# A change to a kernel

A Trainium2 kernel in Tile for eight cores. Each change is traced through the code before it is run; then its result is given, and at the end why.

## The inputs

From the reference program:

~~~python
kernel_name = 'mk_adj_resnorm_d2_adj_r2_6a0649'
~~~

The reference program's inputs, by name, type and shape, before any split over the cores:

~~~text
x: bfloat16 [2048, 256]
adj: bfloat16 [2048, 2048]
L1_gnn_W_sa: bfloat16 [256, 256]
L1_gnn_a_sa: bfloat16 [1, 512]
L1_gnn_W_gcnb: bfloat16 [256, 256]
L1_gnn_b_gcnb: bfloat16 [256]
L1_gnn_Wa: bfloat16 [1, 512]
L1_gnn_ba: bfloat16 [1]
L1_gnn_Wb: bfloat16 [1, 512]
L1_gnn_bb: bfloat16 [1]
~~~

## The kernel

This version passes the check below.

~~~python
from concourse import bass, mybir
from concourse.libnrt import PhysicalAddress, get_dma_mask_from_physical, logical_to_physical_core_id
F32 = mybir.dt.float32
BF16 = mybir.dt.bfloat16
ALU = mybir.AluOpType
ACT = mybir.ActivationFunctionType
ENG = mybir.EngineType
PSUM = bass.MemoryType.PSUM
GROUPS = [list(range(8))]
BIG = 1e30
D = 256
PIECES = ((0, 0, 64), (0, 64, 128), (1, 0, 64), (1, 64, 128))
def input_shard_spec():
    return {"adj": (("core_a", "core_b", "hbm"), None)}
def kernel(tc, ins, outs):
    nc = tc.nc
    x, adj = ins["x"], ins["adj"]
    W_sa, a_sa = ins["L1_gnn_W_sa"], ins["L1_gnn_a_sa"]
    W_g, b_g = ins["L1_gnn_W_gcnb"], ins["L1_gnn_b_gcnb"]
    Wa, ba, Wb, bb = ins["L1_gnn_Wa"], ins["L1_gnn_ba"], ins["L1_gnn_Wb"], ins["L1_gnn_bb"]
    out = outs[0]
    V, S, G, T = nc.vector, nc.scalar, nc.gpsimd, nc.tensor
    AX = mybir.AxisListType.X
    with tc.tile_pool(name="c", bufs=1) as cp, tc.tile_pool(name="w", bufs=2) as wp, tc.tile_pool(
        name="ps", bufs=1, space=PSUM
    ) as pp, tc.manual_schedule(engines={ENG.PE, ENG.DVE, ENG.Activation, ENG.SP, ENG.Pool}):
        a0c = [cp.tile([128, 512], BF16, name=f"a0c{c}") for c in range(4)]
        a1h = [cp.tile([128, 1024], BF16, name=f"a1h{c}") for c in range(2)]
        a_nat = [[a[:] for a in a0c], [a1h[c // 2][:, (c % 2) * 512 : (c % 2 + 1) * 512] for c in range(4)]]
        m_nat = [[cp.tile([128, 512], BF16, name=f"m_nat{t}{c}") for c in range(4)] for t in range(2)]
        x_sb = [cp.tile([128, 4, 257], BF16, name=f"x_sb{c}") for c in range(4)]
        x_loc = cp.tile([128, 2, D], BF16, name="x_loc")
        wsa = cp.tile([128, 2, D], BF16, name="wsa")
        wsaT = cp.tile([128, 2, D], BF16, name="wsaT")
        wg = cp.tile([128, 2, 258], BF16, name="wg")
        wr2 = cp.tile([128, 2, 2], BF16, name="wr2")
        bg_row = cp.tile([1, 258], BF16, name="bg_row")
        a_row = cp.tile([1, 512], BF16, name="a_row")
        a_rep = cp.tile([128, 4, 128], BF16, name="a_rep")
        ones_m = cp.tile([128, 128], BF16, name="ones_m")
        ident = cp.tile([128, 128], BF16, name="ident")
        eps = cp.tile([128, 2], F32, name="eps")
        NH = cp.tile([128, 1], F32, name="NH")
        warm = cp.tile([128, 512], BF16, name="warm")
        dummy = cp.tile([128, 1], F32, name="dummy")
        at = cp.tile([128, 16, 256], BF16, name="at")
        nt = cp.tile([128, 16, 256], BF16, name="nt")
        edge = cp.tile([128, 16, 256], BF16, name="edge")
        eraw = cp.tile([128, 4, 2, 256], BF16, name="eraw")
        sl_sb = cp.tile([128, 256], F32, name="sl_sb")
        et = cp.tile([128, 16, 256], BF16, name="et")
        x1p = [cp.tile([128, 258], BF16, name=f"x1p{t}") for t in range(2)]
        x1a = [cp.tile([128, 8, 130], BF16, name=f"x1a{t}") for t in range(2)]
        x1b = [cp.tile([128, 8, 128], BF16, name=f"x1b{t}") for t in range(2)]
        x1t = cp.tile([128, 2, 256], BF16, name="x1t")
        sr = [cp.tile([128, 8, 1], F32, name=f"sr{t}") for t in range(2)]
        msr = [cp.tile([128, 3, 8], F32, name=f"msr{t}") for t in range(2)]
        kmul = cp.tile([128, 3, 8], F32, name="kmul")
        th = cp.tile([128, 2, 2], F32, name="th")
        sg = cp.tile([128, 2, 2], F32, name="sg")
        isg = cp.tile([128, 2], F32, name="isg")
        den = cp.tile([128, 2], F32, name="den")
        ca = cp.tile([128, 2], F32, name="ca")
        wl_rep = cp.tile([128, 2, 128], BF16, name="wl_rep")
        pe = cp.tile([128, 2], F32, name="pe")
        uA = cp.tile([128, 2, 256], BF16, name="uA")
        hp = [cp.tile([128, 258], BF16, name=f"hp{t}") for t in range(2)]
        hg = [cp.tile([128, 8, 258], BF16, name=f"hg{t}") for t in range(2)]
        o_loc = [cp.tile([128, D], BF16, name=f"o_loc{t}") for t in range(2)]
        og = [cp.tile([128, 8, D], BF16, name=f"og{t}") for t in range(2)]
        V.memset(warm[:], 0.0)
        for c in range(4):
            V.memset(x_sb[c][:, :, 256:257], 1.0)
        V.memset(eps[:], 1e-5)
        V.memset(NH[:], -0.5)
        for i, v in enumerate((-1.0, 1.0 / 0.99, -0.01)):
            V.memset(kmul[:, i, :], v)
        for t in range(2):
            V.memset(hp[t][:, 256:258], 1.0)
        V.memset(og[1][:], 0.0)
        xv = x.rearrange("(c q p) d -> c p q d", p=128, q=4)
        def load_a0(eng, c):
            eng.dma_start(a_nat[0][c], adj[0:128, c * 512 : (c + 1) * 512])
        def load_a1(eng, c):
            eng.dma_start(a1h[c][:], adj[128:256, c * 1024 : (c + 1) * 1024])
        def load_x(eng, c):
            eng.dma_start(x_sb[c][:, :, 0:256], xv[c])
        load_a0(nc.sync, 0)
        load_a0(S, 2)
        load_a0(nc.sync, 1)
        load_a0(S, 3)
        S.activation(dummy[:], eps[:, 0:1], ACT.Sqrt)
        load_a1(nc.sync, 0)
        load_a1(nc.sync, 1)
        load_x(nc.sync, 0)
        load_x(nc.sync, 1)
        nc.sync.dma_start(wsa[:], W_sa.rearrange("(k p) d -> p k d", p=128))
        load_x(nc.sync, 2)
        load_x(nc.sync, 3)
        pid = nc.sync.partition_id()
        nc.sync.dma_start(x_loc[:], x[bass.ds(pid * 256, 256), :].rearrange("(t p) d -> p t d", t=2))
        G.dma_start(a_row[:], a_sa[:, :])
        G.memset(ident[:], 1.0)
        G.affine_select(
            out=ident[:], in_=ident[:], pattern=[[1, 128]], compare_op=ALU.is_equal, fill=0.0, base=0,
            channel_multiplier=-1,
        )
        G.memset(ones_m[:], 1.0)
        G.memset(og[0][:], 0.0)
        coll = tc.collective(
            replica_groups=GROUPS,
            shared_outs=[x1a[0][:], x1b[0][:], x1a[1][:], x1b[1][:], hg[0][:], hg[1][:], og[0][:], og[1][:]], sems=10,
        )
        cc = coll.__enter__()
        nc.sync.dma_start(wg[:, :, 0:256], W_g.rearrange("(k p) d -> p k d", p=128))
        with nc.allow_non_contiguous_dma(reason="tiny"):
            for n, W in ((0, Wa), (1, Wb)):
                wv = W.rearrange("o (h k p) -> (o p) h k", p=128, k=2)
                nc.sync.dma_start(wg[:, :, 256 + n], wv[:, 0, :])
                nc.sync.dma_start(wr2[:, :, n], wv[:, 1, :])
            nc.sync.dma_start(bg_row[:, 0:256], b_g.rearrange("(o n) -> o n", o=1))
            nc.sync.dma_start(bg_row[:, 256:257], ba.rearrange("(o n) -> o n", o=1))
            nc.sync.dma_start(bg_row[:, 257:258], bb.rearrange("(o n) -> o n", o=1))
        def bank(name, n, dt=F32):
            return pp.tile([128, 512], dt, name=name, tag=f"b{n}")
        def warmup(n, w):
            for _ in range(n):
                T.matmul(w, warm[:, 0:128], warm[:, 0 : w.shape[-1]], start=True, stop=True, skip_group_check=True)
        trs, trs_at = {}, {}
        def a_tr(t, g, n, eng=S):
            tr = bank(f"tr{t}{g}", n)
            trs[t, g] = tr
            for q in range(4):
                T.matmul(
                    tr[:, q * 128 : (q + 1) * 128], a_nat[t][g][:, q * 128 : (q + 1) * 128], ident[:],
                    start=(q == 0), stop=(q == 3), skip_group_check=True,
                )
            js, sl = slice(4 * g, 4 * g + 4), slice(t * 128, (t + 1) * 128)
            trs_at[t, g] = lambda e: (e.copy if e is S else e.tensor_copy)(
                at[:, js, sl], tr[:].rearrange("p (q i) -> p q i", q=4)
            )
            if eng is not None:
                trs_at[t, g](eng)
        def m_tr(t, g, eng):
            tr = trs[t, g]
            for q in range(4):
                T.matmul(
                    tr[:, q * 128 : (q + 1) * 128], m_nat[t][g][:, q * 128 : (q + 1) * 128], dg[t][:],
                    start=False, stop=(q == 3), skip_group_check=True,
                )
            js, sl = slice(4 * g, 4 * g + 4), slice(t * 128, (t + 1) * 128)
            src = tr[:].rearrange("p (q i) -> p q i", q=4)
            if eng is S:
                S.copy(nt[:, js, sl], src)
            else:
                V.tensor_copy(nt[:, js, sl], src)
        def mm1(t, g):
            for q in range(4):
                j = 4 * g + q
                T.matmul(
                    acc[t][:, 0:257], nt[:, j, t * 128 : (t + 1) * 128], x_sb[g][:, q, :],
                    start=(j == 0), stop=(j == 15),
                )
        cn = [cp.tile([128, 4], F32, name=f"cn{t}") for t in range(2)]
        dg = [cp.tile([128, 128], BF16, name=f"dg{t}") for t in range(2)]
        rr = [cp.tile([128, 1], F32, name=f"rr{t}") for t in range(2)]
        def count(t, c):
            V.tensor_scalar(
                out=m_nat[t][c][:], in0=a_nat[t][c], scalar1=0.0, scalar2=0.0, op0=ALU.is_gt, op1=ALU.add,
                accum_out=cn[t][:, c : c + 1],
            )
        def ratio(t):
            cj = wp.tile([128, 4], F32, name="cj")
            cm = wp.tile([128, 1], F32, name="cm")
            V.tensor_scalar(
                out=cj[:], in0=cn[t][:], scalar1=2.5e-25, scalar2=0.0, op0=ALU.max, op1=ALU.add, accum_out=cm[:]
            )
            G.tensor_tensor(out=rr[t][:], in0=cm[:], in1=NH[:], op=ALU.pow)
        def diag(t):
            V.tensor_scalar(out=dg[t][:], in0=ident[:], scalar1=rr[t][:], scalar2=None, op0=ALU.mult)
        def big(t, g, eng=V):
            js, sl = slice(4 * g, 4 * g + 4), slice(t * 128, (t + 1) * 128)
            if g >= 2:
                eng.tensor_scalar(
                    out=edge[:, js, sl], in0=at[:, js, sl], scalar1=0.0, scalar2=None, op0=ALU.not_equal
                )
            else:
                eng.tensor_scalar(
                    out=edge[:, js, sl], in0=at[:, js, sl], scalar1=0.0, scalar2=BIG, op0=ALU.is_equal, op1=ALU.mult
                )
        def ln1(t, fill=()):
            fill = list(fill)
            w = wp.tile([128, D], F32, name="w")
            deg = acc[t][:, 256:257]
            V.scalar_tensor_tensor(
                out=w[:], in0=x_loc[:, t, :], scalar=deg, in1=acc[t][:, 0:256], op0=ALU.mult, op1=ALU.add
            )
            e2 = wp.tile([128, 1], F32, name="e2")
            V.tensor_scalar(out=e2[:], in0=deg, scalar1=deg, scalar2=1e-5, op0=ALU.mult, op1=ALU.mult)
            st = wp.tile([128, 6], F32, name="st")
            mv = wp.tile([128, 2], F32, name="mv")
            V.bn_stats(out=st[:], in_=w[:])
            if fill:
                fill.pop(0)()
            V.bn_aggr(out=mv[:], in_=st[:])
            sd = wp.tile([128, 1], F32, name="sd")
            S.activation(sd[:], mv[:, 1:2], ACT.Sqrt, bias=e2[:])
            dot = wp.tile([128, 1], F32, name="dot")
            junk = wp.tile([128, D], F32, name="junk")
            V.scalar_tensor_tensor(
                out=junk[:], in0=w[:], scalar=mv[:, 0:1], in1=mi[:, 0:256], op0=ALU.subtract, op1=ALU.mult,
                accum_out=dot[:],
            )
            rs = wp.tile([128, 1], F32, name="rs")
            V.reciprocal(rs[:], sd[:])
            def high():
                V.tensor_scalar(out=x1p[t][:, 0:1], in0=dot[:], scalar1=rs[:], scalar2=None, op0=ALU.mult)
            if t == 0:
                high()
            V.tensor_scalar(
                out=x1p[t][:, 2:258], in0=w[:], scalar1=mv[:, 0:1], scalar2=rs[:], op0=ALU.subtract, op1=ALU.mult
            )
            if t == 1:
                high()
            V.scalar_tensor_tensor(
                out=x1p[t][:, 1:2], in0=dot[:], scalar=rs[:], in1=x1p[t][:, 0:1], op0=ALU.mult, op1=ALU.subtract
            )
        incs = {}
        def send(s, dst, src):
            incs[s] = incs.get(s, 0) + cc.remote_dma_broadcast_einops(
                dst, src, remote_sem=cc.sems[s], repeat="R p f -> S p R f"
            )
        def left_a(t):
            sl = slice(t * 128, (t + 1) * 128)
            tx = bank("tx", 5 if t == 0 else 4, BF16)
            for k in range(2):
                T.transpose(tx[:, k * 128 : (k + 1) * 128], x1p[t][:, 2 + k * 128 : 130 + k * 128], ident[:])
            (S.copy if t == 0 else V.tensor_copy)(x1t[:, :, sl], tx[:, 0:256].rearrange("p (k i) -> p k i", k=2))
        def left_b(t):
            for k in range(2):
                T.matmul(
                    sl_ps[:, t * 128 : (t + 1) * 128], wl_rep[:, k, :], x1t[:, k, t * 128 : (t + 1) * 128],
                    start=(k == 0), stop=(k == 1), skip_group_check=True,
                )
        def left_c(t):
            S.copy(sl_sb[:, t * 128 : (t + 1) * 128], sl_ps[:, t * 128 : (t + 1) * 128])
        wps = bank("wps", 0)
        warmup(4, wps[:])
        warmup(1, wps[:, 0:128])
        arp = bank("arp", 0)
        for g in (0, 2, 1, 3):
            a_tr(0, g, 1 + g)
            count(0, g)
        ratio(0)
        for b in range(4):
            T.matmul(
                arp[:, b * 128 : (b + 1) * 128], a_row[0:1, b * 128 : (b + 1) * 128], ones_m[0:1, :],
                start=(b == 0), stop=(b == 3), skip_group_check=True,
            )
        S.copy(a_rep[:], arp[:].rearrange("p (q i) -> p q i", q=4))
        count(1, 0)
        diag(0)
        big(0, 0, G)
        a_tr(1, 0, 6, eng=None)
        a_tr(1, 1, 5, eng=None)
        count(1, 1)
        count(1, 2)
        a_tr(1, 2, 7, eng=None)
        m_tr(0, 0, S)
        m_tr(0, 1, V)
        m_tr(0, 2, S)
        m_tr(0, 3, S)
        count(1, 3)
        ratio(1)
        big(0, 1, G)
        acc = [bank("acc0", 0), None]
        mm1(0, 0)
        a_tr(1, 3, 1, eng=None)
        wtp = bank("wtp", 2, BF16)
        for b in range(2):
            for k in range(2):
                T.transpose(
                    wtp[:, (2 * b + k) * 128 : (2 * b + k + 1) * 128], wsa[:, k, b * 128 : (b + 1) * 128], ident[:]
                )
        trs_at[1, 0](V)
        diag(1)
        trs_at[1, 1](V)
        S.copy(wsaT[:], wtp[:].rearrange("p (b d) -> p b d", b=2))
        trs_at[1, 2](S)
        trs_at[1, 3](S)
        big(1, 0, G)
        mm1(0, 1)
        mm1(0, 2)
        big(0, 2)
        m_tr(1, 0, V)
        mm1(0, 3)
        mi = bank("mi", 3)
        for b in range(2):
            T.matmul(mi[:, 0:256], a_rep[:, 2 + b, :], wsaT[:, b, :], start=(b == 0), stop=(b == 1))
        m_tr(1, 1, S)
        m_tr(1, 2, S)
        ln1(0)
        m_tr(1, 3, S)
        big(0, 3)
        acc[1] = bank("acc1", 6)
        mm1(1, 0)
        mm1(1, 1)
        mm1(1, 2)
        mm1(1, 3)
        send(0, x1a[0][:], x1p[0][:, 0:130])
        send(1, x1b[0][:], x1p[0][:, 130:258])
        def project(t):
            ph = bank("ph", 2)
            for k in range(2):
                T.matmul(
                    ph[:, 0:256], x1t[:, k, t * 128 : (t + 1) * 128], wsa[:, k, :], start=(k == 0), stop=(k == 1)
                )
            S.copy(hp[t][:, 0:256], ph[:, 0:256])
            send(3 * t + 2, hg[t][:], hp[t][:])
        left_a(0)
        wlp = bank("wlp", 4)
        for k in range(2):
            for b in range(2):
                T.matmul(
                    wlp[:, k * 128 : (k + 1) * 128], wsaT[:, b, k * 128 : (k + 1) * 128], a_rep[:, b, :],
                    start=(b == 0), stop=(b == 1),
                )
        S.copy(wl_rep[:], wlp[:, 0:256].rearrange("p (k d) -> p k d", k=2))
        project(0)
        sl_ps = bank("sl_ps", 5)
        left_b(0)
        fbs = [bank("fb0", 1), bank("fb1", 7)]
        for t in range(2):
            T.matmul(fbs[t][:, 0:258], ones_m[0:1, :], bg_row[:], start=True, stop=False, skip_group_check=True)
        UA = bank("UA", 0)
        def xs(t, r, k):
            return x1a[t][:, r, 2:130] if k == 0 else x1b[t][:, r, :]
        def mma(t, k):
            for r in range(8):
                T.matmul(
                    UA[:, k * 256 : (k + 1) * 256], xs(t, r, k), at[:, 2 * r + t, :],
                    start=(t == 0 and r == 0 and k == 0), stop=(t == 1 and r == 7), skip_group_check=True,
                )
        opened = set()
        def mme(t, h, rs, stop=False):
            for r in rs:
                T.matmul(
                    UE[h][:, 0:257], et[:, 2 * r + t, h * 128 : (h + 1) * 128], hg[t][:, r, 0:257],
                    start=h not in opened, stop=stop and r == rs[-1], skip_group_check=True,
                )
                opened.add(h)
        def escale(t):
            G.tensor_tensor(out=sr[t][:], in0=x1a[t][:, :, 0:1], in1=x1a[t][:, :, 1:2], op=ALU.add)
            G.tensor_tensor(
                out=msr[t][:], in0=kmul[:], in1=sr[t][:].rearrange("p r o -> p o r").to_broadcast([128, 3, 8]),
                op=ALU.mult,
            )
        def escore(t, r):
            j = 2 * r + t
            sc = wp.tile([128, 256], F32, name="sc", bufs=4)
            V.scalar_tensor_tensor(
                out=sc[:], in0=sl_sb[:], scalar=sr[t][:, r, :], in1=edge[:, j, :], op0=ALU.add, op1=ALU.max
            )
            S.activation(et[:, j, :], sc[:], ACT.Exp, bias=msr[t][:, 2, r : r + 1], scale=-0.99)
        def escore2(t, r):
            sc = wp.tile([128, 2, 256], F32, name="sc2", bufs=3)
            for q in range(2):
                V.tensor_scalar(
                    out=sc[:, q, :], in0=sl_sb[:], scalar1=msr[t][:, 0, r + q : r + q + 1], scalar2=msr[t][:, 1, r + q : r + q + 1],
                    op0=ALU.max, op1=ALU.add,
                )
            er = eraw[:, 2 * t + r // 2 - 2, :, :]
            S.activation(er, sc[:], ACT.Exp, scale=-0.99)
            js = slice(2 * r + t, 2 * r + t + 3, 2)
            G.tensor_tensor(out=et[:, js, :], in0=er, in1=edge[:, js, :], op=ALU.mult)
        for i, ap in ((0, x1a[0]), (1, x1b[0]), (2, hg[0])):
            cc.wait_inc(cc.sems[i], incs[i], acquire=[ap[:]])
        mma(0, 0)
        escale(0)
        ln1(1)
        left_c(0)
        S.activation(dummy[:], eps[:, 0:1], ACT.Exp)
        send(3, x1a[1][:], x1p[1][:, 0:130])
        send(4, x1b[1][:], x1p[1][:, 130:258])
        def mma_k1(rs):
            for r in rs:
                T.matmul(
                    UA[:, 256:512], xs(0, r, 1), at[:, 2 * r, :], start=False, stop=False, skip_group_check=True,
                )
        left_a(1)
        mma_k1(range(0, 3))
        big(1, 1)
        big(1, 2)
        big(1, 3)
        left_b(1)
        left_c(1)
        project(1)
        for i, ap in ((3, x1a[1]), (4, x1b[1]), (5, hg[1])):
            cc.wait_inc(cc.sems[i], incs[i], acquire=[ap[:]])
        escale(1)
        mma_k1(range(3, 8))
        escore(0, 0)
        slc = bank("slc", 3)
        for t in range(2):
            for k in range(2):
                T.matmul(
                    slc[:, t : t + 1], x1t[:, k, t * 128 : (t + 1) * 128], wl_rep[:, k, 0:1],
                    start=(t == 0 and k == 0), stop=(k == 1), skip_group_check=True,
                )
        for t in range(2):
            for k in range(2):
                T.matmul(
                    fbs[t][:, 256:258], x1t[:, k, t * 128 : (t + 1) * 128], wr2[:, k, :], start=False, stop=False,
                    skip_group_check=True,
                )
        mma(1, 0)
        mma(1, 1)
        UE = [bank("UE0", 6), bank("UE1", 4)]
        escore2(0, 4)
        escore2(0, 6)
        escore(0, 1)
        S.activation(pe[:], slc[:, 0:2], ACT.Exp, scale=0.01)
        escore2(1, 4)
        escore2(1, 6)
        escore(0, 2)
        S.copy(uA[:], UA[:].rearrange("p (k i) -> p k i", k=2))
        escore(0, 3)
        mme(0, 0, (0, 4, 5, 1))
        mme(0, 1, (0, 4, 5, 1))
        mme(0, 0, (6, 7))
        for t in range(2):
            sl = slice(t * 128, (t + 1) * 128)
            for k in range(2):
                T.matmul(
                    fbs[t][:, 0:258], uA[:, k, sl], wg[:, k, :], start=False, stop=(k == 1), skip_group_check=True
                )
        mme(0, 0, (2, 3))
        mme(0, 1, (6, 7, 2, 3))
        escore(1, 0)
        for t in range(2):
            S.activation(th[:, t, :], fbs[t][:, 256:258], ACT.Tanh, scale=0.5)
        escore(1, 1)
        escore(1, 2)
        escore(1, 3)
        V.tensor_scalar(out=pe[:], in0=pe[:], scalar1=1e-5, scalar2=None, op0=ALU.mult)
        V.tensor_scalar(out=sg[:], in0=th[:], scalar1=0.5, scalar2=0.5, op0=ALU.mult, op1=ALU.add)
        t1s = []
        for t in range(2):
            t1 = wp.tile([128, D], F32, name="t1")
            V.tensor_scalar(
                out=t1[:], in0=fbs[t][:, 0:256], scalar1=sg[:, t, 1:2], scalar2=0.5, op0=ALU.mult, op1=ALU.mult
            )
            t1s.append(t1)
        V.tensor_scalar(out=isg[:], in0=sg[:, :, 0], scalar1=1e-15, scalar2=0.5, op0=ALU.max, op1=ALU.mult)
        V.reciprocal(isg[:], isg[:])
        mme(1, 0, (4, 5))
        mme(1, 1, (4, 5))
        mme(1, 0, (6, 7, 0, 1, 2, 3), stop=True)
        mme(1, 1, (6, 7, 0, 1, 2, 3), stop=True)
        y2s, mvs, rss = [None, None], [None, None], [None, None]
        def weight(t):
            V.scalar_tensor_tensor(
                out=den[:, t : t + 1], in0=UE[t][:, 256:257], scalar=pe[:, t : t + 1], in1=isg[:, t : t + 1],
                op0=ALU.add, op1=ALU.mult,
            )
        def mix(t):
            t2 = wp.tile([128, D], F32, name="t2")
            V.scalar_tensor_tensor(
                out=t2[:], in0=t1s[t][:], scalar=den[:, t : t + 1], in1=UE[t][:, 0:256], op0=ALU.mult, op1=ALU.add
            )
            y2s[t] = t2
        def gate(t):
            V.reciprocal(ca[:, t : t + 1], den[:, t : t + 1])
            t3 = wp.tile([128, D], F32, name="t3")
            S.activation(t3[:], y2s[t][:], ACT.Tanh, scale=ca[:, t : t + 1])
            y2s[t] = t3
        def residual(t):
            y2 = wp.tile([128, D], F32, name="y2")
            V.scalar_tensor_tensor(
                out=y2[:], in0=y2s[t][:], scalar=0.5, in1=x1p[t][:, 2:258], op0=ALU.mult, op1=ALU.add
            )
            y2s[t] = y2
        def moments(t):
            st = wp.tile([128, 6], F32, name="st2")
            mvs[t] = wp.tile([128, 2], F32, name="mv2")
            V.bn_stats(out=st[:], in_=y2s[t][:])
            if t == 1:
                finish(0)
            V.bn_aggr(out=mvs[t][:], in_=st[:])
            rss[t] = wp.tile([128, 1], F32, name="rs2")
            if t == 0:
                v = wp.tile([128, 1], F32, name="v2")
                V.tensor_scalar(out=v[:], in0=mvs[t][:, 1:2], scalar1=1e-5, scalar2=None, op0=ALU.add)
                G.tensor_tensor(out=rss[t][:], in0=v[:], in1=NH[:], op=ALU.pow)
            else:
                sd = wp.tile([128, 1], F32, name="sd2")
                S.activation(sd[:], mvs[t][:, 1:2], ACT.Sqrt, bias=eps[:, 0:1])
                def late():
                    V.reciprocal(rss[t][:], sd[:])
                return late
        def finish(t):
            V.tensor_scalar(
                out=o_loc[t][:], in0=y2s[t][:], scalar1=mvs[t][:, 0:1], scalar2=rss[t][:], op0=ALU.subtract,
                op1=ALU.mult,
            )
        weight(0)
        mix(0)
        weight(1)
        gate(0)
        mix(1)
        gate(1)
        S.activation(dummy[:], eps[:, 0:1], ACT.Sqrt)
        residual(0)
        moments(0)
        residual(1)
        moments(1)()
        finish(1)
        for arm in tc.SwitchCoreId([ENG.Pool]):
            me = arm.logical % 8
            dst = logical_to_physical_core_id(arm.logical - me, arm.node_id_4, trn_type="TRN2")
            pa = PhysicalAddress.from_phys(dst, node_id=arm.node_id_4)
            mask = get_dma_mask_from_physical(arm.pa.phys % 128, dst)
            for i, (t, lo, hi) in enumerate(PIECES):
                cc.remote_dma(
                    og[t][lo:hi, me, :], o_loc[t][lo:hi, :], remote_sem=cc.sems[6 + i], pid=pa.pnc,
                    routing_id=pa.rid, dma_engine_mask=mask,
                )
            if me == 0:
                total = 0
                for r in range(8):
                    src = logical_to_physical_core_id(arm.logical - me + r, arm.node_id_4, trn_type="TRN2")
                    total += bin(get_dma_mask_from_physical(src, dst)).count("1")
                for i, (t, lo, hi) in enumerate(PIECES):
                    cc.wait_inc(cc.sems[6 + i], total, acquire=[og[t][lo:hi]])
        coll.__exit__(None, None, None)
        ov = out.rearrange("(r t p) d -> t p r d", p=128, t=2)
        for t, lo, hi in PIECES:
            nc.sync.dma_start(ov[t][lo:hi], og[t][lo:hi])
~~~

## The check

Each version is built for the chip and then run in the instruction-level simulator with its race detector on. The run must end, and the outputs must be finite and agree with the reference within bounds. A version can fail by a data race, a semaphore race, a deadlock, NaN or inf, wrong values, a read of memory that it has not written, or a refusal by the build. The simulator fills memory that was never written with NaN and refuses most reads of bytes that still belong to an earlier tile. Tile gives a tile its slot at its first write; tiles of one tag take their slots in the order in which the code first writes them, while other ready work may be reordered; a deadlock over slots is found when the kernel is built.

## Change 1, to the kernel above

~~~diff
--- before.py
+++ after.py
@@ -1,3 +1,4 @@
+import math
 from concourse import bass, mybir
 from concourse.libnrt import PhysicalAddress, get_dma_mask_from_physical, logical_to_physical_core_id
 F32 = mybir.dt.float32
@@ -7,7 +8,6 @@
 ENG = mybir.EngineType
 PSUM = bass.MemoryType.PSUM
 GROUPS = [list(range(8))]
-BIG = 1e30
 D = 256
 PIECES = ((0, 0, 64), (0, 64, 128), (1, 0, 64), (1, 64, 128))
 def input_shard_spec():
@@ -46,7 +46,7 @@
         at = cp.tile([128, 16, 256], BF16, name="at")
         nt = cp.tile([128, 16, 256], BF16, name="nt")
         edge = cp.tile([128, 16, 256], BF16, name="edge")
-        eraw = cp.tile([128, 4, 2, 256], BF16, name="eraw")
+        eraw = cp.tile([128, 16, 256], BF16, name="eraw")
         sl_sb = cp.tile([128, 256], F32, name="sl_sb")
         et = cp.tile([128, 16, 256], BF16, name="et")
         x1p = [cp.tile([128, 258], BF16, name=f"x1p{t}") for t in range(2)]
@@ -64,6 +64,9 @@
         wl_rep = cp.tile([128, 2, 128], BF16, name="wl_rep")
         pe = cp.tile([128, 2], F32, name="pe")
         uA = cp.tile([128, 2, 256], BF16, name="uA")
+        e001 = cp.tile([128, 1], F32, name="e001")
+        srl = cp.tile([128, 2], F32, name="srl")
+        dj = cp.tile([128, 2], F32, name="dj")
         hp = [cp.tile([128, 258], BF16, name=f"hp{t}") for t in range(2)]
         hg = [cp.tile([128, 8, 258], BF16, name=f"hg{t}") for t in range(2)]
         o_loc = [cp.tile([128, D], BF16, name=f"o_loc{t}") for t in range(2)]
@@ -73,10 +76,11 @@
             V.memset(x_sb[c][:, :, 256:257], 1.0)
         V.memset(eps[:], 1e-5)
         V.memset(NH[:], -0.5)
-        for i, v in enumerate((-1.0, 1.0 / 0.99, -0.01)):
+        for i, v in enumerate((-1.0, 1.0, -0.99)):
             V.memset(kmul[:, i, :], v)
         for t in range(2):
             V.memset(hp[t][:, 256:258], 1.0)
+        V.memset(e001[:], math.exp(-0.01))
         V.memset(og[1][:], 0.0)
         xv = x.rearrange("(c q p) d -> c p q d", p=128, q=4)
         def load_a0(eng, c):
@@ -180,13 +184,14 @@
             V.tensor_scalar(out=dg[t][:], in0=ident[:], scalar1=rr[t][:], scalar2=None, op0=ALU.mult)
         def big(t, g, eng=V):
             js, sl = slice(4 * g, 4 * g + 4), slice(t * 128, (t + 1) * 128)
-            if g >= 2:
+            if eng is V:
                 eng.tensor_scalar(
                     out=edge[:, js, sl], in0=at[:, js, sl], scalar1=0.0, scalar2=None, op0=ALU.not_equal
                 )
             else:
                 eng.tensor_scalar(
-                    out=edge[:, js, sl], in0=at[:, js, sl], scalar1=0.0, scalar2=BIG, op0=ALU.is_equal, op1=ALU.mult
+                    out=edge[:, js, sl], in0=at[:, js, sl], scalar1=0.0, scalar2=0.0, op0=ALU.is_equal,
+                    op1=ALU.is_equal,
                 )
         def ln1(t, fill=()):
             fill = list(fill)
@@ -309,13 +314,18 @@
         mm1(1, 3)
         send(0, x1a[0][:], x1p[0][:, 0:130])
         send(1, x1b[0][:], x1p[0][:, 130:258])
+        def decay(t):
+            G.tensor_tensor(out=srl[:, t : t + 1], in0=x1p[t][:, 0:1], in1=x1p[t][:, 1:2], op=ALU.add)
+            G.tensor_tensor(out=dj[:, t : t + 1], in0=e001[:], in1=srl[:, t : t + 1], op=ALU.pow)
+            G.tensor_copy(hp[t][:, 256:257], dj[:, t : t + 1])
+        decay(0)
         def project(t):
             ph = bank("ph", 2)
             for k in range(2):
                 T.matmul(
                     ph[:, 0:256], x1t[:, k, t * 128 : (t + 1) * 128], wsa[:, k, :], start=(k == 0), stop=(k == 1)
                 )
-            S.copy(hp[t][:, 0:256], ph[:, 0:256])
+            S.activation(hp[t][:, 0:256], ph[:, 0:256], ACT.Copy, scale=dj[:, t : t + 1])
             send(3 * t + 2, hg[t][:], hp[t][:])
         left_a(0)
         wlp = bank("wlp", 4)
@@ -355,29 +365,30 @@
                 out=msr[t][:], in0=kmul[:], in1=sr[t][:].rearrange("p r o -> p o r").to_broadcast([128, 3, 8]),
                 op=ALU.mult,
             )
-        def escore(t, r):
+        def eexp(t, r):
             j = 2 * r + t
-            sc = wp.tile([128, 256], F32, name="sc", bufs=4)
-            V.scalar_tensor_tensor(
-                out=sc[:], in0=sl_sb[:], scalar=sr[t][:, r, :], in1=edge[:, j, :], op0=ALU.add, op1=ALU.max
-            )
-            S.activation(et[:, j, :], sc[:], ACT.Exp, bias=msr[t][:, 2, r : r + 1], scale=-0.99)
-        def escore2(t, r):
-            sc = wp.tile([128, 2, 256], F32, name="sc2", bufs=3)
+            S.activation(eraw[:, j, :], sl_sb[:], ACT.Exp, bias=msr[t][:, 2, r : r + 1], scale=-0.99)
+        def emin(t, r, n=1):
+            js = slice(2 * r + t, 2 * (r + n - 1) + t + 1, 2)
+            V.tensor_tensor(out=et[:, js, :], in0=eraw[:, js, :], in1=edge[:, js, :], op=ALU.min)
+        scs = {}
+        def esum(t, r):
+            sc = scs[t, r] = wp.tile([128, 2, 256], F32, name="sc2", bufs=3)
             for q in range(2):
                 V.tensor_scalar(
-                    out=sc[:, q, :], in0=sl_sb[:], scalar1=msr[t][:, 0, r + q : r + q + 1], scalar2=msr[t][:, 1, r + q : r + q + 1],
-                    op0=ALU.max, op1=ALU.add,
-                )
-            er = eraw[:, 2 * t + r // 2 - 2, :, :]
-            S.activation(er, sc[:], ACT.Exp, scale=-0.99)
+                    out=sc[:, q, :], in0=sl_sb[:], scalar1=msr[t][:, 0, r + q : r + q + 1],
+                    scalar2=msr[t][:, 1, r + q : r + q + 1], op0=ALU.max, op1=ALU.add,
+                )
+        def emul(t, r):
             js = slice(2 * r + t, 2 * r + t + 3, 2)
-            G.tensor_tensor(out=et[:, js, :], in0=er, in1=edge[:, js, :], op=ALU.mult)
+            S.activation(eraw[:, js, :], scs[t, r][:], ACT.Exp, scale=-0.99)
+            G.tensor_tensor(out=et[:, js, :], in0=eraw[:, js, :], in1=edge[:, js, :], op=ALU.mult)
         for i, ap in ((0, x1a[0]), (1, x1b[0]), (2, hg[0])):
             cc.wait_inc(cc.sems[i], incs[i], acquire=[ap[:]])
         mma(0, 0)
         escale(0)
         ln1(1)
+        decay(1)
         left_c(0)
         S.activation(dummy[:], eps[:, 0:1], ACT.Exp)
         send(3, x1a[1][:], x1p[1][:, 0:130])
@@ -399,7 +410,6 @@
             cc.wait_inc(cc.sems[i], incs[i], acquire=[ap[:]])
         escale(1)
         mma_k1(range(3, 8))
-        escore(0, 0)
         slc = bank("slc", 3)
         for t in range(2):
             for k in range(2):
@@ -416,32 +426,40 @@
         mma(1, 0)
         mma(1, 1)
         UE = [bank("UE0", 6), bank("UE1", 4)]
-        escore2(0, 4)
-        escore2(0, 6)
-        escore(0, 1)
+        eexp(0, 0)
+        esum(0, 4)
+        emin(0, 0)
+        emul(0, 4)
+        esum(0, 6)
+        eexp(0, 1)
+        emul(0, 6)
+        emin(0, 1)
+        esum(1, 4)
         S.activation(pe[:], slc[:, 0:2], ACT.Exp, scale=0.01)
-        escore2(1, 4)
-        escore2(1, 6)
-        escore(0, 2)
-        S.copy(uA[:], UA[:].rearrange("p (k i) -> p k i", k=2))
-        escore(0, 3)
-        mme(0, 0, (0, 4, 5, 1))
-        mme(0, 1, (0, 4, 5, 1))
-        mme(0, 0, (6, 7))
+        eexp(0, 2)
+        emul(1, 4)
+        esum(1, 6)
+        emin(0, 2)
+        V.tensor_copy(uA[:], UA[:].rearrange("p (k i) -> p k i", k=2))
+        eexp(0, 3)
+        emul(1, 6)
+        emin(0, 3)
+        for r in range(4):
+            eexp(1, r)
+            if r % 2:
+                emin(1, r - 1, 2)
+        first = (0, 4, 5, 1, 2, 6, 7, 3)
+        mme(0, 0, first)
+        mme(0, 1, first[:4])
         for t in range(2):
             sl = slice(t * 128, (t + 1) * 128)
             for k in range(2):
                 T.matmul(
                     fbs[t][:, 0:258], uA[:, k, sl], wg[:, k, :], start=False, stop=(k == 1), skip_group_check=True
                 )
-        mme(0, 0, (2, 3))
-        mme(0, 1, (6, 7, 2, 3))
-        escore(1, 0)
+        mme(0, 1, first[4:])
         for t in range(2):
             S.activation(th[:, t, :], fbs[t][:, 256:258], ACT.Tanh, scale=0.5)
-        escore(1, 1)
-        escore(1, 2)
-        escore(1, 3)
         V.tensor_scalar(out=pe[:], in0=pe[:], scalar1=1e-5, scalar2=None, op0=ALU.mult)
         V.tensor_scalar(out=sg[:], in0=th[:], scalar1=0.5, scalar2=0.5, op0=ALU.mult, op1=ALU.add)
         t1s = []
@@ -453,10 +471,9 @@
             t1s.append(t1)
         V.tensor_scalar(out=isg[:], in0=sg[:, :, 0], scalar1=1e-15, scalar2=0.5, op0=ALU.max, op1=ALU.mult)
         V.reciprocal(isg[:], isg[:])
-        mme(1, 0, (4, 5))
-        mme(1, 1, (4, 5))
-        mme(1, 0, (6, 7, 0, 1, 2, 3), stop=True)
-        mme(1, 1, (6, 7, 0, 1, 2, 3), stop=True)
+        second = (4, 5, 0, 1, 6, 7, 2, 3)
+        mme(1, 0, second, stop=True)
+        mme(1, 1, second, stop=True)
         y2s, mvs, rss = [None, None], [None, None], [None, None]
         def weight(t):
             V.scalar_tensor_tensor(
~~~

### Trace

1. Hunks, in order.
- `import math` is added, `BIG` removed.
- `eraw` becomes `[128, 16, 256]`. New F32 tiles: `e001`, `srl`, `dj`.
- `kmul` constants become (-1, 1, -0.99); `e001` is memset to exp(-0.01).
- `big` selects its form by engine and writes 0/1 in both forms.
- `decay(t)` on GpSimd writes `srl`, `dj` and `hp[t][:, 256:257]`; `project` scales by `dj`.
- `escore`/`escore2` become `eexp`, `emin`, `esum`, `emul`; tag `sc` goes, `sc2` stays at 3 slots.
- `decay(1)` is added after `ln1(1)`; `escore(0, 0)` goes.
- The score sequence is reordered; `uA` is copied by VectorE; the `mme` calls are reordered with `first` and `second`.

2. Names. Does anything still use a removed name? `BIG` stood only in `big`, now replaced. Every printed call of `escore` and `escore2` is deleted. `sr` is still written and read in `escale`. `math` is imported at the top. No stale name remains.

3. Space. `eraw` goes from 4·2·256·2 = 4096 to 16·256·2 = 8192 bytes per partition. The removed `sc` tag frees 4·1024 = 4096. The net growth is three tiny tiles.

4. Algebra. The old weight was exp(-0.99·max(z,0) - 0.01·sr), with z = sl + sr. Now `eexp` gives exp(-0.99·sl + msr[2]) with `msr[2]` = -0.99·sr, which is exp(-0.99 z). `emin` takes the minimum with `edge`: on an edge, min(exp(-0.99 z), 1) = exp(-0.99·max(z,0)); off an edge, min(positive, 0) = 0. `esum` gives max(sl, -sr) + 1·sr = max(z, 0), and `emul` forms exp(-0.99·that) times `edge`. Both lack exp(-0.01·sr), which must come from `hp`.

5. Does `hp` supply it? `dj` = `pow(e001, srl)`. The base is in0, as in `rr`, where `cm` to the -0.5 puts the exponent in in1. So `dj` = exp(-0.01)^sr = exp(-0.01·sr). `srl` is the sum of `x1p` columns 0 and 1, the same high and low parts that `escale` adds on the receivers. Columns 0 to 255 of `hp` are scaled by `dj`; column 256, previously 1.0, becomes `dj`. `UE[:, 256]` is then the sum of et·dj, matching the old denominator, and `pe` (exp(0.01·sl)·1e-5) still fits. Column 256 rounds `dj` to bf16, at most about 0.2 percent per source for values near 1. The numerators round similarly, so a large error is not indicated.

6. `edge` everywhere 0/1? The VectorE form is `not_equal` 0. The GpSimd form is (at == 0) == 0: at = 0 gives 1, then 0; nonzero gives 0, then 1. The GpSimd calls cover (0,0), (0,1), (1,0); the VectorE calls cover (0,2), (0,3), (1,1), (1,2), (1,3). That is all eight blocks, each called before the first `emin`.

7. Indices by hand. `emin(0, 0)`: slice(0, 1, 2), giving j = 0. `emin(0, 3)`: slice(6, 7, 2), j = 6. `emin(1, 0, 2)`: slice(1, 4, 2), j = 1, 3. `emin(1, 2, 2)`: slice(5, 8, 2), j = 5, 7. `emul(0, 4)`: slice(8, 11, 2), j = 8, 10. `emul(1, 6)`: slice(13, 16, 2), j = 13, 15. Together with `emul(0, 6)` = 12, 14 and `emul(1, 4)` = 9, 11, all 16 rows of `et` are written, and each `eraw` row is written by `eexp` or `emul` before its read. Shapes `[128, 2, 256]` agree with `scs`. No row stays unwritten.

8. Slots of `sc2`. Three slots take (0,4), (0,6), (1,4); the fourth, (1,6), needs (0,4) released. Its last reader is the Exp in `emul(0, 4)`, written well before `esum(1, 6)` and depending only on `esum(0, 4)`.

9. Does a cycle arise between VectorE and ScalarE? VectorE: esum04, emin00, esum06, emin01, esum14, esum16, emin02, uA, emin03, emin(1,0,2), emin(1,2,2). ScalarE: eexp00, emul04, eexp01, emul06, pe, eexp02, emul14, eexp03, emul16, eexp10 to 13, th. emin00 needs eexp00, which heads the ScalarE list. emul06 needs esum06, which sits behind only emin00. emul14 needs esum14, behind emin01, which needs eexp01, earlier. emul16 needs esum16, behind esum14. uA needs `mma(1, 1)`, which does not depend on any score. `pe` needs `slc`, issued on TensorE before the `mma(1, …)` calls. `th` needs `fbs`, hence `uA` and the `mme(0, …)` calls, all fed by earlier entries. Every edge points backwards.

10. `decay` on the Pool queue. `decay(0)` reads `x1p[0]` columns 0 and 1, last written by `ln1(0)` on VectorE, and stands before `project(0)`, whose ScalarE read of `dj` gets a Tile wait. `send(2, …)` follows both writers of `hp[0]`. Could `decay(1)` be stuck behind `wait_inc` for sems 0 to 2? Those counts come from sends 0 to 2 of all cores, which need only `decay(0)`; `decay(1)` then follows and precedes `send(5)`. Which engine carries `wait_inc` is not printed, but either choice leaves the order acyclic. The earlier `V.memset(hp[t][:, 256:258], 1.0)` is ordered before the GpSimd write through Tile's tracking, so the 1.0 cannot land last.

11. GpSimd chain srl, dj, copy: the Trainium skill page on GPSIMD warns that consecutive Pool instructions are no barrier between cores. Here each core reads back only its own 16 partitions, and Tile tracks the dependency besides.

12. Operand legality. `decay` touches SBUF only, so GpSimd meets no PSUM. `pow` on GpSimd with `[128, 1]` F32 operands already stands in `ratio`. The Copy activation takes a PSUM input and a `[128, 1]` F32 pointer scale; the Trainium skill page on ScalarE gives scale as an immediate or a per-partition pointer and has copy in every set. Whether the builder restricts Copy in some other way is not printed; its default bias is untouched. VectorE `min` has two SBUF inputs, both from partition 0, so the quadrant hang does not arise. `uA` is a VectorE read of PSUM with one tensor input and an SBUF bf16 output.

13. PSUM groups. `mme(0, 0, first)` starts bank 6 at r = 0 only; `mme(0, 1, first[:4])` starts bank 4 at r = 0; `first[4:]` and both `second` calls find `h` in `opened`. Each half receives 8 + 8 matmuls, with `first` and `second` permutations of 0 to 7 and `stop` on r = 3 of t = 1. The `fbs` matmuls in between are in banks 1 and 7, so no cleared bit harms an open group. VectorE reading `UA` in bank 0 follows the last `mma`, and no later matmul writes that bank.

14. Overflow. Can exp(-0.99 z) become inf, now that the clamp comes after the exponential? That needs z below about -89. The input scales are not printed; normalised rows with a usual weight scale would give z of a few units. Even an inf is cut to 1 or 0 by `min`, since an inf input yields no NaN there. Only a check on intermediate values at extreme inputs would object.

15. Weighing. No certain fault appears. The riskiest new access is ScalarE's read of `dj` and the outgoing `hp` column 256, closed by `decay(t)` preceding `project(t)`, with its send after both writers. The residual risks are a builder rule on Copy with a pointer scale, bf16 rounding of `dj`, and overflow at unusual scores. The forecast is a pass.

Verdict before the run: it passes the check (chance of passing: 86 in 100).

### Result

The version passed the check.

## Why change 1 passed

A near version read memory that it had not written, or went out of bounds:

~~~text
concourse.bass_interp.WorkerFailure: Worker process crashed during simulation: 1 (exit code 1), 8 (exit code 1)
Worker 1 raised RuntimeError: Attempt to read data for sbuf tensor hp0_166 (id: 67) accessed memory that's partially uninitialized
(The other workers' errors are in this exception's `raised`, and on stderr.)
~~~

From that version to this one:

~~~diff
--- before.py
+++ after.py
@@ -79,4 +79,6 @@
         for i, v in enumerate((-1.0, 1.0, -0.99)):
             V.memset(kmul[:, i, :], v)
+        for t in range(2):
+            V.memset(hp[t][:, 256:258], 1.0)
         V.memset(e001[:], math.exp(-0.01))
         V.memset(og[1][:], 0.0)
~~~

The place most easily broken is column 257 of `hp`. `send(3 * t + 2, hg[t][:], hp[t][:])` reads all 258 columns. `project` now writes columns 0 to 255 through `S.activation(hp[t][:, 0:256], ...)`, and `decay` writes only column 256 through `G.tensor_copy(hp[t][:, 256:257], dj[:, t : t + 1])`. Column 257 has one writer: `V.memset(hp[t][:, 256:258], 1.0)`. Once `decay` overwrites column 256, that memset looks redundant, yet it still covers the last column.

The near version lacked those two lines. Its message says a read of `hp0_166` "accessed memory that's partially uninitialized". It names the tensor but not the reader; the code has one reader of `hp[0]`, the send, so the unwritten part is column 257. No arithmetic uses it: `mme` reads `hg[t][:, r, 0:257]`. The broadcast reads it all the same.

The deciding rule, given by the check and the message, is that every byte that a send like this one reads must have been written, whether or not its value is used later. In the passing version the early memset puts 1.0 there, and Tile orders it before `decay`'s overlapping write of column 256, so `dj` lands last.

The trace in hindsight. The algebra of steps 4 to 7 held and the outcome was right, but the `hp` column count was missed. Step 5's rounding figure is also too small: bf16 keeps 8 significant bits, so just above 1, where `dj` lies for a negative `srl`, the error can reach about 0.4 percent, and 0.2 percent holds only just below 1.

Step 10 is false in "both writers of hp[0]": there are three, and the third, the memset, alone supplies column 257. It cites that memset only for "the 1.0 cannot land last". Step 15 repeats "both writers" and names column 256, not 257.

Step 10 is also false in "need only `decay(0)`": sends 0 and 1 need `ln1(0)`, and send 2 also needs `project(0)`. Its open question about which engine carries `wait_inc` is void: by default the call executes nothing and holds no engine.

The pass settles, for the build and these inputs, the doubts over Copy with a pointer scale, bf16 `dj` and overflow; it does not settle them for the chip.

To carry over. When a new instruction overwrites part of what a memset filled, count the columns that the later whole-tile send reads against the columns each remaining writer covers, including columns no arithmetic uses.
